# A change to a kernel

A Trainium2 kernel in Tile for eight cores. Each change is traced through the code before it is run; then its result is given, and at the end why.

## The inputs

From the reference program:

~~~python
kernel_name = 'mk_adj_preln_d2_adj_r2_16781a'
_drawn_inputs = setup_float32
def setup_float32(seed: int=0):
    np.random.seed(seed)
    _w = jnp.asarray
    def _rec_inputs():
        import jax
        import jax.numpy as jnp
        _gk = jax.random.key(0)
        x = -0.0002928 + 1 * jax.random.normal(jax.random.fold_in(_gk, 1), (4096, 256), jnp.float32)
        _a = jax.random.bernoulli(jax.random.fold_in(_gk, 2), 0.000976562, (4096, 4096))
        _af = _a.astype(jnp.float32)
        adj = _af
        return (x, adj)
    x, adj = _rec_inputs()
    def _L0_gnn_setup():
        import jax, jax.numpy as jnp
        import numpy as np
        N = 4096
        D_IN = 256
        D_OUT = 256
        NEG_BIG = -9000000000000000.0
        key = jax.random.key(0)
        kx, ka, kw, kb, kn, ke = jax.random.split(key, 6)
        x = jax.random.normal(kx, (N, D_IN), dtype=jnp.float32)
        adj = (jax.random.uniform(ka, (N, N)) > 0.9).astype(jnp.float32)
        stdv = 1.0 / np.sqrt(D_OUT)
        weight = jax.random.uniform(kw, (D_IN, D_OUT), minval=-stdv, maxval=stdv, dtype=jnp.float32)
        bias = jax.random.uniform(kb, (D_OUT,), minval=-stdv, maxval=stdv, dtype=jnp.float32)
        node_w = jax.random.uniform(kn, (D_IN, 1), minval=-1.0, maxval=1.0, dtype=jnp.float32)
        stdv_e = 1.0 / np.sqrt(D_IN)
        edge_w = jax.random.uniform(ke, (D_IN, D_IN), minval=-stdv_e, maxval=stdv_e, dtype=jnp.float32)
        return {'x': x, 'adj': adj, 'weight': weight, 'bias': bias, 'node_w': node_w, 'edge_w': edge_w}
    _L0_gnn_all = _L0_gnn_setup()
    _L0_gnn_in = {k: v for k, v in _L0_gnn_all.items() if k in ('weight', 'bias', 'node_w', 'edge_w')}
    del _L0_gnn_all
    def _L1_gnn_setup():
        import jax, jax.numpy as jnp
        import numpy as np
        N = 4096
        DIN = 256
        DOUT = 256
        key = jax.random.key(0)
        k1, k2, k3 = jax.random.split(key, 3)
        H_in = jax.random.normal(k1, (N, DIN), dtype=jnp.float32)
        u = jax.random.uniform(k2, (N, N), dtype=jnp.float32)
        upper = (u < 0.005).astype(jnp.float32)
        upper = jnp.triu(upper, k=1)
        A = upper + upper.T
        limit = np.sqrt(6.0 / (DIN + DOUT)).astype(np.float32)
        W = jax.random.uniform(k3, (DIN, DOUT), dtype=jnp.float32, minval=-limit, maxval=limit)
        return {'H_in': H_in, 'A': A, 'W': W}
    _L1_gnn_all = _L1_gnn_setup()
    _L1_gnn_in = {k: v for k, v in _L1_gnn_all.items() if k in ('W',)}
    del _L1_gnn_all
    return {'x': x, 'adj': adj, 'L0_gnn_weight': _L0_gnn_in['weight'], 'L0_gnn_bias': _L0_gnn_in['bias'], 'L0_gnn_node_w': _L0_gnn_in['node_w'], 'L0_gnn_edge_w': _L0_gnn_in['edge_w'], 'L1_gnn_W': _L1_gnn_in['W']}
def setup_float32(seed=0):
    import zlib
    import numpy as np
    out = dict(_drawn_inputs(seed))
    spreads = {}
    factors = {'L0_gnn_weight': 8.0, 'L0_gnn_node_w': 8.0, 'L0_gnn_edge_w': 8.0}
    for name, (base, spread) in spreads.items():
        noise = np.random.default_rng([zlib.crc32(name.encode()), seed]).standard_normal(out[name].shape)
        drawn = base * np.exp(spread * noise) if base else spread * noise
        out[name] = jnp.asarray(drawn.astype(out[name].dtype))
    for name, factor in factors.items():
        out[name] = (out[name] * factor).astype(out[name].dtype)
    return out
def setup_inputs():
    return {k: jnp.asarray(v).astype(jnp.bfloat16) for k, v in setup_float32(0).items()}
~~~

## The kernel

This version passes the check below.

~~~python
from contextlib import ExitStack
import concourse.bass as bass
from concourse import mybir
from concourse import masks
F32 = mybir.dt.float32
BF = mybir.dt.bfloat16
ALU = mybir.AluOpType
ACT = mybir.ActivationFunctionType
AX = mybir.AxisListType
RG = [list(range(8))]
NEG = -9000000000000000.0
EPS = 1e-5
R8 = ("core_a", "core_b", "hbm")
def input_shard_spec():
    return {"adj": (R8, None), "x": (R8, None)}
def kernel(tc, ins, outs):
    with ExitStack() as es:
        _body(tc, ins, outs, es)
def _body(tc, ins, outs, es):
    nc = tc.nc
    adj, x = ins["adj"], ins["x"]
    W0, B0 = ins["L0_gnn_weight"], ins["L0_gnn_bias"]
    NW, EW, W1 = ins["L0_gnn_node_w"], ins["L0_gnn_edge_w"], ins["L1_gnn_W"]
    out = outs[0]
    V, S, T, G, SP = nc.vector, nc.scalar, nc.tensor, nc.gpsimd, nc.sync
    sb = es.enter_context(tc.sbuf_pool(name="sb", bufs=1))
    wk = es.enter_context(tc.sbuf_pool(name="wk", bufs=2))
    pse = es.enter_context(tc.psum_pool(name="pe", bufs=2))
    pst = es.enter_context(tc.psum_pool(name="pt", bufs=2))
    pso = es.enter_context(tc.psum_pool(name="po", bufs=1))
    psm = es.enter_context(tc.psum_pool(name="pm", bufs=1))
    es.enter_context(tc.manual_schedule())
    def sync_after(late, early, why):
        tc.add_manual_dep(late.ins, early.ins.name,
                          mybir.DependencyInfo(mybir.DependencyClass.Sync, mybir.DependencyReason.DATA), reason=why)
    xs = sb.tile([128, 4, 256], BF, name="xs")
    xv = x[:, :].rearrange("(t p) d -> p t d", p=128)
    SP.dma_start(out=xs[:, 0:1, :], in_=xv[:, 0:1, :])
    SP.dma_start(out=xs[:, 1:4, :], in_=xv[:, 1:4, :])
    ew = sb.tile([128, 2, 256], BF, name="ew")
    SP.dma_start(out=ew[:], in_=EW[:, :].rearrange("(a p) d -> p a d", p=128))
    adjn = [sb.tile([128, 4096], BF, name=f"adjn{t}") for t in range(4)]
    SP.dma_start(out=adjn[0][:], in_=adj[0:128, :])
    nwb = sb.tile([128, 256], BF, name="nwb")
    bb = sb.tile([128, 256], BF, name="bb")
    w0 = sb.tile([128, 2, 256], BF, name="w0")
    w1 = sb.tile([128, 2, 256], BF, name="w1")
    SP.dma_start(out=nwb[:], in_=NW[:, 0:1].rearrange("d o -> o d").broadcast_to([128, 256]))
    nc.scalar.preload_act_table_set("natural_log_exp_and_others")
    ident = sb.tile([128, 128], BF, name="ident")
    masks.make_identity(nc, ident[:])
    identf = sb.tile([128, 128], F32, name="identf")
    V.tensor_copy(identf[:], ident[:])
    onesf = sb.tile([128, 128], F32, name="onesf")
    V.memset(onesf[:], 1.0)
    epst = sb.tile([128, 1], F32, name="epst")
    V.memset(epst[:], EPS)
    hT = [sb.tile([128, 8, 256], BF, name=f"hT{t}", tag=f"hT{t}") for t in range(4)]
    hN = [sb.tile([128, 8, 256], BF, name=f"hN{t}") for t in range(4)]
    la = sb.tile([128, 8, 4], F32, name="la")
    lg = sb.tile([128, 4], F32, name="lg")
    mv1 = sb.tile([128, 4, 2], F32, name="mv1")
    r1 = sb.tile([128, 4], F32, name="r1")
    b1 = sb.tile([128, 4], F32, name="b1")
    hb = sb.tile([128, 4, 256], BF, name="hb")
    hn = sb.tile([128, 4, 256], BF, name="hn")
    hTo = sb.tile([128, 4, 256], BF, name="hTo")
    qT = sb.tile([128, 2, 512], BF, name="qT")
    mm = sb.tile([128, 2, 256], BF, name="mm")
    et = sb.tile([128, 2, 256], BF, name="et")
    def stats(t):
        st = wk.tile([128, 6], F32, name="st")
        V.bn_stats(st[:], xs[:, t, :])
        V.bn_aggr(mv1[:, t, :], st[:])
    def rstd(a, b):
        S.activation(r1[:, a:b], mv1[:, a:b, 1], ACT.Ln, bias=epst[:])
        S.activation(r1[:, a:b], r1[:, a:b], ACT.Exp, scale=-0.5)
    def norm(t):
        V.scalar_tensor_tensor(b1[:, t:t + 1], mv1[:, t, 0:1], -1.0, r1[:, t:t + 1], ALU.mult, ALU.mult)
        V.tensor_scalar(hn[:, t, :], xs[:, t, :], r1[:, t:t + 1], b1[:, t:t + 1], ALU.mult, ALU.add)
    tps = {}
    def transp(t):
        tps[t] = pst.tile([128, 2, 128], BF, name="tp", tag="pt")
        for kh in range(2):
            T.transpose(tps[t][:, kh, :], hn[:, t, kh * 128:(kh + 1) * 128], ident[:])
    def evac_h(t):
        return V.tensor_scalar(hTo[:, t, :], tps[t][:].rearrange("p a b -> p (a b)"), 0.0, None, ALU.max)
    def relu_h(t):
        V.tensor_scalar(hb[:, t, :], hn[:, t, :], 0.0, None, ALU.max)
    def q_mm(a, b):
        qp = pse.tile([128, 2, 512], F32, name="qp", tag="e")
        n = (b - a) * 128
        for k2 in range(2):
            for kh in range(2):
                T.matmul(qp[:, k2, :n], lhsT=mm[:, kh, k2 * 128:(k2 + 1) * 128],
                         rhs=hTo[:, a:b, kh * 128:(kh + 1) * 128], start=(kh == 0), stop=(kh == 1))
        V.tensor_copy(qT[:, :, a * 128:b * 128], qp[:, :, :n])
    cc0 = tc.collective(replica_groups=RG, shared_outs=[d[:] for d in hT + hN] + [la[:]], sems=9)
    cc = cc0.__enter__()
    waits = []
    def send(c, dst, src, sem):
        waits.append((dst, sem, c.remote_dma_broadcast_einops(dst[:], src, remote_sem=sem, repeat="R p f -> S p R f")))
    def settle(c):
        for dst, sem, inc in waits:
            c.wait_inc(sem, inc, acquire=[dst[:]])
        waits.clear()
    stats(0)
    rstd(0, 1)
    for t in range(1, 4):
        stats(t)
        if t == 1:
            norm(0)
            transp(0)
    rstd(1, 4)
    evac_h(0)
    send(cc, hT[0], hTo[:, 0, :], cc.sems[0])
    norm(1)
    transp(1)
    norm(2)
    transp(2)
    evac_h(1)
    send(cc, hT[1], hTo[:, 1, :], cc.sems[1])
    norm(3)
    evac_h(2)
    transp(3)
    send(cc, hT[2], hTo[:, 2, :], cc.sems[2])
    ev3 = evac_h(3)
    send(cc, hT[3], hTo[:, 3, :], cc.sems[3])
    etp = pst.tile([128, 2, 2, 128], BF, name="etp", tag="pt")
    for kh in range(2):
        for nh in range(2):
            T.transpose(etp[:, nh, kh, :], ew[:, kh, nh * 128:(nh + 1) * 128], ident[:])
    S.copy(et[:], etp[:].rearrange("p a b c -> p a (b c)"))
    mp = pse.tile([128, 2, 256], F32, name="mp", tag="e")
    for kh in range(2):
        for nh in range(2):
            T.matmul(mp[:, kh, :], lhsT=et[:, nh, kh * 128:(kh + 1) * 128], rhs=et[:, nh, :], start=(nh == 0), stop=(nh == 1))
    S.copy(mm[:], mp[:])
    for t in range(4):
        relu_h(t)
        send(cc, hN[t], hb[:, t, :], cc.sems[4 + t])
    q_mm(0, 4)
    for a, src in ((1, adj[128:256, :]),):
        sync_after(SP.dma_start(out=adjn[a][:], in_=src), ev3, "adj1 behind hT")
    for t in range(4):
        hf = wk.tile([128, 256], F32, name="hf")
        S.activation(hf[:], xs[:, t, :], ACT.Relu, bias=b1[:, t:t + 1], scale=r1[:, t:t + 1])
        jk = wk.tile([128, 256], F32, name="jk")
        V.tensor_tensor_reduce(jk[:], hf[:], nwb[:], 1.0, 0.0, ALU.mult, ALU.add, lg[:, t:t + 1])
    send(cc, la, lg[:], cc.sems[8])
    settle(cc)
    cc0.__exit__(None, None, None)
    SP.dma_start(out=bb[:], in_=B0[:].rearrange("(o d) -> o d", o=1).broadcast_to([128, 256]))
    SP.dma_start(out=w0[:], in_=W0[:, :].rearrange("(a p) d -> p a d", p=128))
    SP.dma_start(out=w1[:], in_=W1[:, :].rearrange("(a p) d -> p a d", p=128))
    adjT = sb.tile([128, 32, 512], BF, name="adjT")
    x1 = sb.tile([128, 4, 256], F32, name="x1")
    gb = sb.tile([128, 4, 256], BF, name="gb")
    dinv = sb.tile([128, 4], F32, name="dinv")
    deg4 = sb.tile([128, 4, 4], F32, name="deg4")
    deg1 = sb.tile([128, 4], F32, name="deg1")
    na = sb.tile([128, 4], F32, name="na")
    gA = [sb.tile([128, 8, 256], BF, name=f"gA{t}") for t in range(4)]
    ngm = sb.tile([128, 1], F32, name="ngm")
    cms = [sb.tile([128, 4], F32, name=f"cm{t}") for t in range(4)]
    nmxs = [sb.tile([128, 1], F32, name=f"nmx{t}") for t in range(4)]
    pss = [sb.tile([128, 4], F32, name=f"ps{t}") for t in range(4)]
    scs = [sb.tile([128, 1], F32, name=f"sc{t}") for t in range(4)]
    xbs = [sb.tile([128, 256], F32, name=f"xb{t}") for t in range(4)]
    def pview(ap, c):
        return ap.rearrange("p (r t q) -> p t r q", r=8, t=4)[:, c]
    def r8(ap):
        return ap.rearrange("p (r q) -> p r q", r=8)
    nms, eps_, ems, pbs, pts, ptts, ops, ups = {}, {}, {}, {}, {}, {}, {}, {}
    def NM(n):
        t, c = divmod(n, 4)
        nms[n] = wk.tile([128, 1024], BF, name="nm", bufs=2)
        V.tensor_scalar(r8(nms[n][:]), pview(adjn[t][:], c), 0.0, NEG, ALU.is_le, ALU.mult)
    def E(n):
        t, c = divmod(n, 4)
        ep = eps_[n] = pse.tile([128, 2, 512], F32, name="ep", tag="e")
        for hh in range(2):
            for kh in range(2):
                T.matmul(ep[:, hh, :], lhsT=qT[:, kh, t * 128:(t + 1) * 128],
                         rhs=hT[c][:, 4 * hh:4 * hh + 4, kh * 128:(kh + 1) * 128], start=(kh == 0), stop=(kh == 1))
    def MSK(n):
        t, c = divmod(n, 4)
        ems[n] = wk.tile([128, 1024], F32, name="em", bufs=6)
        V.tensor_tensor_reduce(ems[n][:], eps_[n][:].rearrange("p a b -> p (a b)"), nms[n][:],
                               1.0, -3.0e38, ALU.add, ALU.max, cms[t][:, c:c + 1])
        if c == 3:
            V.tensor_reduce(nmxs[t][:], cms[t][:], axis=AX.X, op=ALU.max, negate=True)
    def EXP(n):
        t, c = divmod(n, 4)
        pbs[n] = wk.tile([128, 1024], BF, name="pb", bufs=4)
        S.activation(pbs[n][:], ems[n][:], ACT.Exp, bias=nmxs[t][:], accum_out=pss[t][:, c:c + 1])
    def MUL(n):
        t, c = divmod(n, 4)
        (G if c == 3 else V).tensor_tensor(r8(pbs[n][:]), r8(pbs[n][:]), pview(adjn[t][:], c), ALU.mult)
    def PT(n):
        pts[n] = pst.tile([128, 8, 128], BF, name="ptp", tag="pt")
        for r in range(8):
            T.transpose(pts[n][:, r, :], pbs[n][:, r * 128:(r + 1) * 128], ident[:])
    def EV(n, eng):
        ptts[n] = wk.tile([128, 8, 128], BF, name="ptt", bufs=3)
        if eng == 0:
            S.copy(ptts[n][:], pts[n][:])
        else:
            V.tensor_copy(ptts[n][:], pts[n][:])
    def PV(n):
        t, c = divmod(n, 4)
        if c == 0:
            ops[t] = pso.tile([128, 2, 128], F32, name="op")
        for dh in range(2):
            for r in range(8):
                T.matmul(ops[t][:, dh, :], lhsT=hN[c][:, r, dh * 128:(dh + 1) * 128], rhs=ptts[n][:, r, :],
                         start=(c == 0 and r == 0 and dh == 0), stop=(c == 3 and r == 7 and dh == 1))
    def DEG(n):
        t, c = divmod(n, 4)
        dj = wk.tile([128, 1024], BF, name="dj", bufs=1)
        S.activation(dj[:], adjn[t][:, c * 1024:(c + 1) * 1024], ACT.Copy, accum_out=deg4[:, t, c:c + 1])
    def SC(t):
        V.reduce_sum(scs[t][:], pss[t][:], axis=AX.X)
        V.reciprocal(scs[t][:], scs[t][:])
        V.tensor_scalar(scs[t][:], scs[t][:], na[:, t:t + 1], None, ALU.mult)
        V.reduce_sum(deg1[:, t:t + 1], deg4[:, t, :], axis=AX.X)
        V.tensor_scalar(deg1[:, t:t + 1], deg1[:, t:t + 1], 1.0, None, ALU.add)
    def XB(t):
        G.tensor_tensor(xbs[t][:], xs[:, t, :], bb[:], ALU.add)
    ots, mvs, r2s, b2s = {}, {}, {}, {}
    def OEV(t):
        ots[t] = wk.tile([128, 2, 128], BF, name="ot")
        V.tensor_copy(ots[t][:], ops[t][:])
    def U(t):
        ups[t] = psm.tile([128, 256], F32, name="up", tag="pm")
        for dh in range(2):
            T.matmul(ups[t][:], lhsT=ots[t][:, dh, :], rhs=w0[:, dh, :], start=(dh == 0), stop=(dh == 1))
    def X1(t):
        V.scalar_tensor_tensor(x1[:, t, :], ups[t][:], scs[t][:], xbs[t][:], ALU.mult, ALU.add)
        st = wk.tile([128, 6], F32, name="st")
        mvs[t] = wk.tile([128, 2], F32, name="mv2")
        V.bn_stats(st[:], x1[:, t, :])
        V.bn_aggr(mvs[t][:], st[:])
        r2s[t] = wk.tile([128, 1], F32, name="r2")
        V.tensor_scalar(r2s[t][:], mvs[t][:, 1:2], EPS, deg1[:, t:t + 1], ALU.add, ALU.mult)
    def LNR(t):
        S.activation(r2s[t][:], r2s[t][:], ACT.Ln)
        S.activation(r2s[t][:], r2s[t][:], ACT.Exp, scale=-0.5)
    def B2(t):
        b2s[t] = wk.tile([128, 1], F32, name="b2")
        V.scalar_tensor_tensor(b2s[t][:], mvs[t][:, 0:1], -1.0, r2s[t][:], ALU.mult, ALU.mult)
    def GR(t):
        S.activation(gb[:, t, :], x1[:, t, :], ACT.Relu, bias=b2s[t][:], scale=r2s[t][:])
    for n in range(4):
        NM(n)
        E(n)
        MSK(n)
        DEG(n)
    NM(4)
    E(4)
    MSK(4)
    NM(5)
    EXP(0)
    MUL(0)
    for t in range(4):
        XB(t)
    for a in (2, 3):
        d = SP.dma_start(out=adjn[a][:], in_=adj[128 * a:128 * a + 128, :])
    for c in range(4):
        SP.dma_start_transpose(out=adjT[:, c * 8:(c + 1) * 8, :], in_=adj[:, c * 1024:(c + 1) * 1024])
    ccg0 = tc.collective(replica_groups=RG, shared_outs=[g[:] for g in gA], sems=4)
    ccg = ccg0.__enter__()
    def NODE0():
        lmx = sb.tile([128, 1], F32, name="lmx")
        V.reduce_max(lmx[:], la[:], axis=AX.XY)
        sm = psm.tile([128, 128], F32, name="smt", tag="pm")
        T.transpose(sm[:1, :], lmx[:], identf[:])
        gm = sb.tile([1, 1], F32, name="gm")
        V.reduce_max(gm[:], sm[:1, :], axis=AX.X)
        smb = psm.tile([128, 1], F32, name="smb", tag="pm")
        T.matmul(smb[:], lhsT=onesf[:1, :], rhs=gm[:], start=True, stop=True)
        V.tensor_scalar(ngm[:], smb[:], -1.0, None, ALU.mult)
    def NODE1():
        le = sb.tile([128, 32], F32, name="le")
        ls = sb.tile([128, 1], F32, name="ls")
        S.activation(le[:], la[:].rearrange("p a b -> p (a b)"), ACT.Exp, bias=ngm[:], accum_out=ls[:])
        S.activation(na[:], lg[:], ACT.Exp, bias=ngm[:])
        ssb = psm.tile([128, 1], F32, name="ssb", tag="pm")
        T.matmul(ssb[:], lhsT=onesf[:], rhs=ls[:], start=True, stop=True)
        rs = sb.tile([128, 1], F32, name="rs")
        V.reciprocal(rs[:], ssb[:])
        V.tensor_scalar(na[:], na[:], rs[:], None, ALU.mult)
    yq = []
    fills = [(t, q, dh, r) for t in range(3) for q in range(4) for dh in range(2) for r in range(8)]
    def l1mm(t, q, dh, r, stop=False):
        T.matmul(yq[q][:, dh, :], lhsT=gA[t][:, r, dh * 128:(dh + 1) * 128], rhs=adjT[:, 4 * r + t, q * 128:(q + 1) * 128],
                 start=(t == 0 and r == 0 and dh == 0), stop=stop)
    def L1(k, lim=3):
        if not yq:
            for i in range(2):
                y = pse.tile([128, 2, 512], F32, name="yp", tag="e")
                yq.extend(y[:, j, 0:256].rearrange("p (a b) -> p a b", a=2) for j in range(2))
        for _ in range(k):
            if not fills or fills[0][0] > lim:
                return
            l1mm(*fills.pop(0))
    def L1own(t):
        for dh in range(2):
            T.matmul(yq[t][:, dh, :], lhsT=gb[:, t, dh * 128:(dh + 1) * 128], rhs=ident[:], start=False, stop=False)
    for n in range(17):
        s, c = divmod(n, 4)
        if n + 5 < 16:
            E(n + 5)
        if n == 2:
            NODE0()
        if n == 3:
            NODE1()
        if n >= 5 and c == 1:
            U(s - 1)
        if n < 16:
            PT(n)
        if n >= 1:
            PV(n - 1)
        if n >= 11:
            L1(16, 0 if n < 14 else 1)
        if c == 2 and s >= 1:
            LNR(s - 1)
        if n + 1 < 16:
            EXP(n + 1)
        if n + 5 < 16:
            MSK(n + 5)
        if c == 0 and s >= 1:
            SC(s - 1)
        if c == 1 and s >= 1:
            pass
        if n + 6 < 16:
            NM(n + 6)
        if n + 1 < 16:
            MUL(n + 1)
        if c == 2 and s >= 1:
            B2(s - 1)
            GR(s - 1)
            send(ccg, gA[s - 1], gb[:, s - 1, :], ccg.sems[s - 1])
            settle(ccg)
        if 4 <= n + 4 < 16:
            DEG(n + 4)
        if n < 16:
            EV(n, 0 if c in (0, 2) and n < 12 else 1)
        if c == 0 and s >= 1:
            OEV(s - 1)
        if c == 1 and s >= 1:
            X1(s - 1)
    U(3)
    X1(3)
    LNR(3)
    B2(3)
    GR(3)
    send(ccg, gA[3], gb[:, 3, :], ccg.sems[3])
    settle(ccg)
    ccg0.__exit__(None, None, None)
    S.activation(dinv[:], deg1[:], ACT.Ln)
    S.activation(dinv[:], dinv[:], ACT.Exp, scale=-0.5)
    L1(1000)
    for t in range(4):
        L1own(t)
    ob = sb.tile([128, 4, 256], BF, name="ob")
    oA = [sb.tile([128, 8, 256], BF, name=f"oA{t}", tag=f"hT{t}") for t in range(4)]
    cco0 = tc.collective(replica_groups=RG, shared_outs=[o[:] for o in oA], sems=4)
    cco = cco0.__enter__()
    ov = out[:, :].rearrange("(r t p) d -> t p r d", r=8, p=128)
    def fin(q):
        yt = wk.tile([128, 2, 128], BF, name="yt")
        V.tensor_copy(yt[:], yq[q])
        zp = psm.tile([128, 256], F32, name="zp", tag="pm")
        for dh in range(2):
            T.matmul(zp[:], lhsT=yt[:, dh, :], rhs=w1[:, dh, :], start=(dh == 0), stop=(dh == 1))
        z = wk.tile([128, 256], F32, name="z")
        S.activation(z[:], zp[:], ACT.Relu, scale=dinv[:, q:q + 1])
        V.tensor_tensor(ob[:, q, :], z[:], x1[:, q, :], ALU.add)
        send(cco, oA[q], ob[:, q, :], cco.sems[q])
        settle(cco)
        SP.dma_start(out=ov[q], in_=oA[q][:])
    def last(q):
        for dh in range(2):
            for r in range(8):
                l1mm(3, q, dh, r, stop=(dh == 1 and r == 7))
    last(0)
    for q in range(4):
        if q < 3:
            last(q + 1)
        fin(q)
    cco0.__exit__(None, None, None)
~~~

## The check

Each version is built for the chip and then run in the instruction-level simulator with its race detector on. The run must end, and the outputs must be finite and agree with the reference within bounds. A version can fail by a data race, a semaphore race, a deadlock, NaN or inf, wrong values, a read of memory that it has not written, or a refusal by the build. The simulator fills memory that was never written with NaN and refuses most reads of bytes that still belong to an earlier tile. Tile gives a tile its slot at its first write; tiles of one tag take their slots in the order in which the code first writes them, while other ready work may be reordered; a deadlock over slots is found when the kernel is built.

## Change 1, to the kernel above

~~~diff
--- before.py
+++ after.py
@@ -36,9 +36,10 @@
     xs = sb.tile([128, 4, 256], BF, name="xs")
     xv = x[:, :].rearrange("(t p) d -> p t d", p=128)
     SP.dma_start(out=xs[:, 0:1, :], in_=xv[:, 0:1, :])
-    SP.dma_start(out=xs[:, 1:4, :], in_=xv[:, 1:4, :])
     ew = sb.tile([128, 2, 256], BF, name="ew")
+    SP.dma_start(out=xs[:, 1:2, :], in_=xv[:, 1:2, :])
     SP.dma_start(out=ew[:], in_=EW[:, :].rearrange("(a p) d -> p a d", p=128))
+    SP.dma_start(out=xs[:, 2:4, :], in_=xv[:, 2:4, :])
     adjn = [sb.tile([128, 4096], BF, name=f"adjn{t}") for t in range(4)]
     SP.dma_start(out=adjn[0][:], in_=adj[0:128, :])
     nwb = sb.tile([128, 256], BF, name="nwb")
@@ -68,10 +69,12 @@
     qT = sb.tile([128, 2, 512], BF, name="qT")
     mm = sb.tile([128, 2, 256], BF, name="mm")
     et = sb.tile([128, 2, 256], BF, name="et")
+    sts = {}
     def stats(t):
-        st = wk.tile([128, 6], F32, name="st")
-        V.bn_stats(st[:], xs[:, t, :])
-        V.bn_aggr(mv1[:, t, :], st[:])
+        sts[t] = wk.tile([128, 6], F32, name="st")
+        V.bn_stats(sts[t][:], xs[:, t, :])
+    def aggr(t):
+        V.bn_aggr(mv1[:, t, :], sts[t][:])
     def rstd(a, b):
         S.activation(r1[:, a:b], mv1[:, a:b, 1], ACT.Ln, bias=epst[:])
         S.activation(r1[:, a:b], r1[:, a:b], ACT.Exp, scale=-0.5)
@@ -86,7 +89,8 @@
     def evac_h(t):
         return V.tensor_scalar(hTo[:, t, :], tps[t][:].rearrange("p a b -> p (a b)"), 0.0, None, ALU.max)
     def relu_h(t):
-        V.tensor_scalar(hb[:, t, :], hn[:, t, :], 0.0, None, ALU.max)
+        S.activation(hb[:, t, :], xs[:, t, :], ACT.Relu, bias=b1[:, t:t + 1], scale=r1[:, t:t + 1])
+    qps = {}
     def q_mm(a, b):
         qp = pse.tile([128, 2, 512], F32, name="qp", tag="e")
         n = (b - a) * 128
@@ -94,7 +98,9 @@
             for kh in range(2):
                 T.matmul(qp[:, k2, :n], lhsT=mm[:, kh, k2 * 128:(k2 + 1) * 128],
                          rhs=hTo[:, a:b, kh * 128:(kh + 1) * 128], start=(kh == 0), stop=(kh == 1))
-        V.tensor_copy(qT[:, :, a * 128:b * 128], qp[:, :, :n])
+        qps[a] = qp
+    def q_ev(a, b):
+        V.tensor_copy(qT[:, :, a * 128:b * 128], qps[a][:, :, :(b - a) * 128])
     cc0 = tc.collective(replica_groups=RG, shared_outs=[d[:] for d in hT + hN] + [la[:]], sems=9)
     cc = cc0.__enter__()
     waits = []
@@ -105,27 +111,17 @@
             c.wait_inc(sem, inc, acquire=[dst[:]])
         waits.clear()
     stats(0)
+    aggr(0)
     rstd(0, 1)
-    for t in range(1, 4):
-        stats(t)
-        if t == 1:
-            norm(0)
-            transp(0)
-    rstd(1, 4)
+    stats(1)
+    norm(0)
+    transp(0)
+    aggr(1)
+    rstd(1, 2)
+    stats(2)
+    aggr(2)
     evac_h(0)
     send(cc, hT[0], hTo[:, 0, :], cc.sems[0])
-    norm(1)
-    transp(1)
-    norm(2)
-    transp(2)
-    evac_h(1)
-    send(cc, hT[1], hTo[:, 1, :], cc.sems[1])
-    norm(3)
-    evac_h(2)
-    transp(3)
-    send(cc, hT[2], hTo[:, 2, :], cc.sems[2])
-    ev3 = evac_h(3)
-    send(cc, hT[3], hTo[:, 3, :], cc.sems[3])
     etp = pst.tile([128, 2, 2, 128], BF, name="etp", tag="pt")
     for kh in range(2):
         for nh in range(2):
@@ -135,24 +131,34 @@
     for kh in range(2):
         for nh in range(2):
             T.matmul(mp[:, kh, :], lhsT=et[:, nh, kh * 128:(kh + 1) * 128], rhs=et[:, nh, :], start=(nh == 0), stop=(nh == 1))
+    norm(1)
+    transp(1)
+    stats(3)
+    aggr(3)
+    rstd(2, 4)
     S.copy(mm[:], mp[:])
+    evac_h(1)
+    send(cc, hT[1], hTo[:, 1, :], cc.sems[1])
+    norm(2)
+    transp(2)
+    q_mm(0, 1)
+    norm(3)
+    evac_h(2)
+    transp(3)
+    send(cc, hT[2], hTo[:, 2, :], cc.sems[2])
+    q_ev(0, 1)
+    evac_h(3)
+    send(cc, hT[3], hTo[:, 3, :], cc.sems[3])
+    q_mm(1, 4)
     for t in range(4):
         relu_h(t)
         send(cc, hN[t], hb[:, t, :], cc.sems[4 + t])
-    q_mm(0, 4)
-    for a, src in ((1, adj[128:256, :]),):
-        sync_after(SP.dma_start(out=adjn[a][:], in_=src), ev3, "adj1 behind hT")
-    for t in range(4):
+    settle(cc)
+    def LOGIT(t):
         hf = wk.tile([128, 256], F32, name="hf")
         S.activation(hf[:], xs[:, t, :], ACT.Relu, bias=b1[:, t:t + 1], scale=r1[:, t:t + 1])
         jk = wk.tile([128, 256], F32, name="jk")
         V.tensor_tensor_reduce(jk[:], hf[:], nwb[:], 1.0, 0.0, ALU.mult, ALU.add, lg[:, t:t + 1])
-    send(cc, la, lg[:], cc.sems[8])
-    settle(cc)
-    cc0.__exit__(None, None, None)
-    SP.dma_start(out=bb[:], in_=B0[:].rearrange("(o d) -> o d", o=1).broadcast_to([128, 256]))
-    SP.dma_start(out=w0[:], in_=W0[:, :].rearrange("(a p) d -> p a d", p=128))
-    SP.dma_start(out=w1[:], in_=W1[:, :].rearrange("(a p) d -> p a d", p=128))
     adjT = sb.tile([128, 32, 512], BF, name="adjT")
     x1 = sb.tile([128, 4, 256], F32, name="x1")
     gb = sb.tile([128, 4, 256], BF, name="gb")
@@ -176,12 +182,13 @@
         t, c = divmod(n, 4)
         nms[n] = wk.tile([128, 1024], BF, name="nm", bufs=2)
         V.tensor_scalar(r8(nms[n][:]), pview(adjn[t][:], c), 0.0, NEG, ALU.is_le, ALU.mult)
+    last_e = {}
     def E(n):
         t, c = divmod(n, 4)
         ep = eps_[n] = pse.tile([128, 2, 512], F32, name="ep", tag="e")
         for hh in range(2):
             for kh in range(2):
-                T.matmul(ep[:, hh, :], lhsT=qT[:, kh, t * 128:(t + 1) * 128],
+                last_e[n] = T.matmul(ep[:, hh, :], lhsT=qT[:, kh, t * 128:(t + 1) * 128],
                          rhs=hT[c][:, 4 * hh:4 * hh + 4, kh * 128:(kh + 1) * 128], start=(kh == 0), stop=(kh == 1))
     def MSK(n):
         t, c = divmod(n, 4)
@@ -251,25 +258,39 @@
         V.scalar_tensor_tensor(b2s[t][:], mvs[t][:, 0:1], -1.0, r2s[t][:], ALU.mult, ALU.mult)
     def GR(t):
         S.activation(gb[:, t, :], x1[:, t, :], ACT.Relu, bias=b2s[t][:], scale=r2s[t][:])
-    for n in range(4):
+    NM(0)
+    E(0)
+    MSK(0)
+    q_ev(1, 4)
+    for n in range(1, 4):
         NM(n)
         E(n)
         MSK(n)
-        DEG(n)
+        DEG(n - 1)
+        if n == 1:
+            d1 = SP.dma_start(out=adjn[1][:], in_=adj[128:256, :])
+            sync_after(d1, last_e[1], "adj1 behind hT")
+    for t in range(4):
+        LOGIT(t)
+    EXP(0)
+    DEG(3)
     NM(4)
     E(4)
     MSK(4)
+    m0 = MUL(0)
+    d2 = SP.dma_start(out=adjn[2][:], in_=adj[256:384, :])
+    sync_after(d2, last_e[4], "adj2 behind hN0")
     NM(5)
-    EXP(0)
-    MUL(0)
-    for t in range(4):
-        XB(t)
-    for a in (2, 3):
-        d = SP.dma_start(out=adjn[a][:], in_=adj[128 * a:128 * a + 128, :])
-    for c in range(4):
+    send(cc, la, lg[:], cc.sems[8])
+    settle(cc)
+    cc0.__exit__(None, None, None)
+    SP.dma_start_transpose(out=adjT[:, 0:8, :], in_=adj[:, 0:1024])
+    SP.dma_start(out=bb[:], in_=B0[:].rearrange("(o d) -> o d", o=1).broadcast_to([128, 256]))
+    SP.dma_start(out=w0[:], in_=W0[:, :].rearrange("(a p) d -> p a d", p=128))
+    SP.dma_start(out=adjn[3][:], in_=adj[384:512, :])
+    SP.dma_start(out=w1[:], in_=W1[:, :].rearrange("(a p) d -> p a d", p=128))
+    for c in range(1, 4):
         SP.dma_start_transpose(out=adjT[:, c * 8:(c + 1) * 8, :], in_=adj[:, c * 1024:(c + 1) * 1024])
-    ccg0 = tc.collective(replica_groups=RG, shared_outs=[g[:] for g in gA], sems=4)
-    ccg = ccg0.__enter__()
     def NODE0():
         lmx = sb.tile([128, 1], F32, name="lmx")
         V.reduce_max(lmx[:], la[:], axis=AX.XY)
@@ -307,7 +328,18 @@
     def L1own(t):
         for dh in range(2):
             T.matmul(yq[t][:, dh, :], lhsT=gb[:, t, dh * 128:(dh + 1) * 128], rhs=ident[:], start=False, stop=False)
+    ccg0 = ccg = None
+    def sendg(t):
+        send(ccg, gA[t], gb[:, t, :], ccg.sems[t])
+        settle(ccg)
     for n in range(17):
+        if n == 4:
+            for t in range(4):
+                XB(t)
+        if n == 7:
+            ccg0 = tc.collective(replica_groups=RG, shared_outs=[g[:] for g in gA], sems=4)
+            ccg = ccg0.__enter__()
+            sendg(0)
         s, c = divmod(n, 4)
         if n + 5 < 16:
             E(n + 5)
@@ -340,8 +372,8 @@
         if c == 2 and s >= 1:
             B2(s - 1)
             GR(s - 1)
-            send(ccg, gA[s - 1], gb[:, s - 1, :], ccg.sems[s - 1])
-            settle(ccg)
+            if n > 7:
+                sendg(s - 1)
         if 4 <= n + 4 < 16:
             DEG(n + 4)
         if n < 16:
~~~

### Trace

1. The hunks in order.
- Loads: `xs` arrives as 0:1, 1:2 and 2:4, with `ew` before the last piece.
- `stats` is split from `aggr` through `sts`; wk tag `st`, 2 slots.
- `relu_h` moves from V on `hn` to S on `xs`, `b1`, `r1`.
- `q_mm` loses its copy, which becomes `q_ev(a, b)` through `qps`; PSUM tag `e`.
- The prologue is reordered: `etp` (tag `pt`) and `mp` (tag `e`) come earlier, `rstd` is three calls, `q_mm` is (0,1) and (1,4).
- `settle(cc)` comes before the logits; `la` is sent after `E(4)`, then a second settle and the exit.
- `last_e` records matmuls; `d1` and `d2` hang on them.
- The first E/MSK block is interleaved with `q_ev(1, 4)`; `DEG` lags by one.
- The `bb`, `w0`, `w1`, `adjn[3]` and `adjT` loads move; `XB` goes to n == 4; `ccg0` is entered at n == 7 with `sendg`.

2. Loads. Does the split leave a column of `xs` unwritten? Indices 0, 1 and 2..3 are covered, and `stats(2)` and `stats(3)` read only the last piece. `ew` is still written before the `etp` transposes read it. Complete cover.

3. `st` slots. `sts[0]` and `sts[1]` take the two slots, and `sts[2]` needs the first. `aggr(0)` is emitted on V before `stats(1)`, and `aggr(1)` before `stats(2)`; `sts[3]` needs the second slot, already released by `aggr(1)`. V never waits for a release behind itself.

4. `mv1` and `r1`. `rstd(0,1)`, `rstd(1,2)` and `rstd(2,4)` write columns 0, 1 and 2..3 of `r1`. The last follows `aggr(2)` and `aggr(3)`. `norm(0)` to `norm(3)` each come after the column they read. S runs copy `et`, then `rstd(2, 4)`, then copy `mm`. `rstd(2, 4)` waits for `aggr(3)` on V, which stands behind `norm(1)`, and `norm(1)` needs only `rstd(1, 2)`, earlier on S. No ring.

5. Tag `pt`, two banks. First writes run tp0, etp, tp1, tp2, tp3, then ptp.
- tp1 takes tp0's slot: `evac_h(0)` is emitted before `transp(1)`.
- tp2 takes etp's: `S.copy(et[:], ...)` comes earlier and needs only the four transposes.
- tp3 takes tp1's: `evac_h(1)` is earlier on V.
- ptp for n = 0 takes tp2's and the next takes tp3's, both read by evacuations long before.

On PE, `transp(1)` waits for `norm(1)`, which V reaches after `evac_h(0)`, and that needs only tp0. Every reader is ahead of the writer that needs its slot.

6. Tag `e`, two slots of two banks each. First writes: mp slot 0, qp(0,1) slot 1, qp(1,4) slot 0, E(0) slot 1, E(1) slot 1, E(2) slot 0, E(3) slot 1, E(4) slot 0.
- qp(1,4) needs mp read: `S.copy(mm[:], mp[:])` comes before both q_mm calls.
- E(0) needs `q_ev(0, 1)`, emitted before `evac_h(3)`.
- E(1) needs MSK(0), and E(2) needs `q_ev(1, 4)`. V has MSK(0) in front of it, which waits for E(0); E(0) uses the other slot and so does not wait on `q_ev(1, 4)`.
- E(3) needs MSK(1), E(4) MSK(2).

Could `q_ev(0, 1)` block `evac_h(3)` in a ring? It waits for `q_mm(0, 1)`, which PE has before `transp(3)` and which needs `hTo` 0 and `mm`. The chain runs one way.

7. q shapes and contents. `q_mm(0, 1)` gives n = 128 with rhs [128,1,128]; `q_mm(1, 4)` gives n = 384 with rhs [128,3,128]. Each k2 fills its own bank, so kh = 0 starts a group and kh = 1 ends it before the next start. `q_ev` writes `qT` columns 0:128, then 128:512 from `qps[1][:, :, :384]`. E(0..3) have t = 0 and read `qT` 0:128; E(4) is the first with t = 1 and reads 128:256, after `q_ev(1, 4)`. Keys 0 and 1 match the calls. The values are those of one 512-wide product.

8. `relu_h` on S. ACTIVATE computes func(scale*in+bias) with per-partition operands. `b1` is written by V in `norm(t)`, all four emitted earlier. The result in bf16 is relu(x·r1+b1), the same as clamping `hn` up to rounding. `hb` has one writer per column, and `send(cc, hN[t], ...)` follows it.

9. Two settles. The first waits on sems 0..7, and `waits.clear()` empties the list; the second handles only sem 8. Could a core wait for something a peer sends only after its own first wait? Peers send hT 0..3 and hN 0..3 before their first settle, and `la` depends on no later receipt of `la`. The dependence across cores is acyclic. E(0) reads `hT[0]` while the collective is still open, after `wait_inc(..., acquire=[dst[:]])`; the acquire names exactly those bytes. The builder's code for enter and exit is not printed.

10. Logits. `LOGIT` fills `lg[:, 0..3]` before `send(cc, la, lg[:], ...)`. `hf` has two slots: the third S activation waits for V's first reduction, which stands behind MSK(3). MSK(3) needs E(3) and NM(3) and nothing from S that is later. EXP(0), next on S, needs `nmxs[0]`, also from MSK(3). `la` is read in NODE0 at n = 2, after the second settle.

11. SP order. `d1` waits for the last matmul of E(1), which needs `hT[1]`, `qT` and a slot, and no load still queued on SP: `adjn[0]` and `nwb` were issued before. NM(4) reads `adjn[1]` after `d1`. `d2` waits for E(4), which needs MSK(2) and `q_ev`, neither needing `adjn[2]`. NM(8), emitted at n = 2, reads `adjn[2]`; NM(12), at n = 6, reads `adjn[3]`; both loads precede the loop. The in-loop DEG starts at 4; 0..3 come from `DEG(n - 1)` and `DEG(3)`, so `deg4[:, 0, :]` is full before `SC(0)` at n = 4.

12. Tags `nm`, `em`, `pb`. NM(4) follows MSK(2) and NM(5) follows MSK(3), so two slots suffice. MSK(4) is the fifth `em` and MSK(5) the sixth; MSK(6) reuses the slot read by EXP(0), emitted earlier.

13. Transposing DMAs. The Trainium skill's hang page warns against crossbar transposes in flight with remote writes. Are any inside an open collective? All four `dma_start_transpose` lines stand after `cc0.__exit__` and before the n == 7 entry, all on SP; Tile serializes transposes against remote-DMA sends. The later entry widens the distance.

14. `XB` at n = 4 on G needs `bb`, issued on SP ahead of `w0`. `X1(0)` at n = 5 is the first reader. G's preceding work is MUL(3), emitted at n = 2, so nothing there depends on X1. U(0) at n = 5 reads `w0`, already issued.

15. `ccg`. `GR(0)` runs at n = 6, where `if n > 7` suppresses the send. At n = 7 the name is bound and `sendg(0)` runs; n = 10 sends 1, n = 14 sends 2, and the tail sends 3. The closure reads the rebound `_body` local, so None is never used. The first `gA[0]` read is at n = 11; `L1(16, 0 if n < 14 else 1)` reaches t = 1 only from n = 14. Every semaphore gets one send and one wait.

16. Weighing. No tag was added and no slot order closes on itself. The riskiest new access is E(0) reading `hT[0]` before `cc0.__exit__`; `c.wait_inc(sem, inc, acquire=[dst[:]])` in the first `settle(cc)` closes it. Next is the split `qT`, closed by `q_ev(1, 4)` ahead of E(4) and in front of E(2)'s slot. What remains open is the builder's unseen collective code. The forecast is a pass.

Verdict before the run: it passes the check (chance of passing: 82 in 100).

### Result

The version passed the check.

## Why change 1 passed

A near version failed with a data race:

~~~text
concourse.bass_interp.WorkerRaceCondition: Worker process crashed during simulation: 1 (exit code 1), 5 (exit code 1), 6 (exit code 1), 7 (exit code 1)
Worker 1 raised bass_rust.RaceCondition: Multi-core race on hT0_142: prior op issued by core 0, current op issued by core 0 (detected on core 0)
READ(hT0_142) without proper synchronization with prior op WRITE(hT0_142) that updates collective_0_88 to 2, but this READ only waited on collective_0_88 >= 0.
[cut]
~~~

From that version to this one:

~~~diff
--- before.py
+++ after.py
@@ -154,4 +154,5 @@
         relu_h(t)
         send(cc, hN[t], hb[:, t, :], cc.sems[4 + t])
+    settle(cc)
     def LOGIT(t):
         hf = wk.tile([128, 256], F32, name="hf")
~~~

The weak place is E(0). Its matmuls read `hT[c]` with c = 0, and the change has E(0) to E(4) run before `send(cc, la, lg[:], cc.sems[8])`, the second `settle(cc)` and `cc0.__exit__`. In the kernel before the change the only `settle(cc)` stood ahead of the exit and of every E, so it protected those reads.

The line that now does so is the added first `settle(cc)`, ahead of `LOGIT`. It runs `c.wait_inc(sem, inc, acquire=[dst[:]])` for the eight buffers `hT` and `hN`. Such a call holds no engine; it makes this core's later reads of the named buffers wait for their count (settled fact from the tools' source). Hence E(0) waits for `hT[0]`, while `la` follows separately on sem 8.

The near version lacks exactly that line. There the only remaining `settle(cc)` comes after E(4), so the acquire binds later reads only. The message says that a READ of `hT0_142` waited on `collective_0_88 >= 0`, although the prior WRITE takes it to 2. The reader is likely a matmul of E(0); the message names no instruction. The deciding rule comes from the settled facts and the message.

On a chip. No chip run of this version is shown, and a pass in the simulator leaves that open.

The trace in hindsight. The forecast was right. Step 9 decided it, and step 16 named the same access, E(0) reading `hT[0]` before the exit, and the line that closes it.

Step 9, "The first settle waits on sems 0..7": `wait_inc` executes nothing by default; later accesses to the acquired buffers wait.

Step 13, "All four `dma_start_transpose` lines": two lines issue four transposes.

Step 15, "reaches t = 1 only from n = 14": t = 0 has 4·2·8 = 64 fills, used up by 16 each at n = 11, 12, 13 and 14, so t = 1 begins at n = 15.

The doubt about the unseen enter and exit code, in steps 9 and 16, is settled by the run as far as the simulator goes.

To carry over. When compute that reads a collective's receive buffers is moved ahead of the collective's exit, check that a `wait_inc` acquiring those very buffers is written before the first such read, not only before the exit.
